# A change to a kernel

A Trainium2 kernel in raw Bass. Each change is traced through the code before it is run; then its result is given, and at the end why.

## The inputs

From the reference program:

~~~python
kernel_name = 'mk_early_fusion_d2_tok_img1024_r4_3ce176'
~~~

The reference program's inputs, by name, type and shape:

~~~text
x: float32 [8, 64, 256, 4]
txt: float32 [8, 32, 256]
L0_tok_Wq_w: float32 [64, 64]
L0_tok_Wq_b: float32 [64]
L0_tok_Wk_w: float32 [64, 64]
L0_tok_Wk_b: float32 [64]
L0_tok_Wv_w: float32 [64, 64]
L0_tok_Wv_b: float32 [64]
L0_tok_w_bias: float32 [256, 256]
L0_tok_out_w: float32 [256, 256]
L0_tok_out_b: float32 [256]
L0_tok_ln_g: float32 [256]
L0_tok_ln_b: float32 [256]
L0_tok_local_mask: bool [256, 256]
L0_attn_W_Q: float32 [512, 256]
L0_attn_W_K: float32 [512, 256]
L0_attn_W_V: float32 [512, 256]
L0_attn_W_g_w: float32 [512, 256]
L0_attn_W_g_b: float32 [512]
L0_attn_W_O: float32 [256, 512]
L0_attn_decay_log: float32 [8]
L0_ffn_weight: float32 [256, 256]
L1_attn_w_qkv: float32 [768, 256]
L1_attn_w_conv1: float32 [256]
L1_ffn_gate_w: float32 [8, 256]
L1_ffn_W1: float32 [8, 384, 256]
L1_ffn_W2: float32 [8, 256, 192]
L1_ffn_Ws1: float32 [768, 256]
L1_ffn_Ws2: float32 [256, 384]
~~~

## The kernel

This version passes the check below. Parts that the changes do not touch are left out, as marked.

~~~python
import itertools
from contextlib import ExitStack
import concourse.bass as bass
from concourse import mybir
F32 = mybir.dt.float32
F32R = mybir.dt.float32r
BF16 = mybir.dt.bfloat16
U8 = mybir.dt.uint8
U32 = mybir.dt.uint32
ALU = mybir.AluOpType
ACT = mybir.ActivationFunctionType
AX = mybir.AxisListType
P = 128
B, F, L, H0 = 8, 64, 256, 4
TXT = 32
D = 256
T = L + TXT
NT = 3
TP = NT * P
ROWS = (P, P, TXT)
NQ = P // TXT
NI = B * T // P
NGR = NI // NT
HA, DK = 8, 64
QR = P // (HA // 2)
DA = HA * DK
E, HE, HS = 8, 192, 384
# ... lines 28 to 30 left out
ACT_POS, ACT_NEG = 7.0, 8.0
ROUND = 12582912.0
FC = D // P
WIDTHS = (T, T - P, 2 * TXT)
SCORE_COLS = sum(WIDTHS)
def ge(eng, sem, value):
    if isinstance(value, int) and value <= 0:
        return
    eng.wait_ge(sem, value)
class Steps:
    def __init__(self, eng, sem, start):
        self.eng, self.sem, self.n = eng, sem, start
    def __call__(self, ins):
        self.n = self.n + 1
        ins.then_inc(self.sem, 1)
        self.eng.wait_ge(self.sem, self.n)
def skewed(eng, step, between=(None,) * 4):
    second, third, last, end = (f or (lambda: None) for f in between)
# ... lines 49 to 64 left out
def token_mixer(nc, g, ins):
    with ExitStack() as ctx:
# ... lines 67 to 70 left out
        ps = g["ps"]
        hres = g["hres"]
        ident, gam = g["ident"], g["gam"]
# ... lines 74 to 96 left out
        tick = sb("a_tick", [P, 1])
# ... lines 98 to 226 left out
            def step(b, s1, s2, s3):
                if s1:
                    qkv_products(b + 2)
                if s3:
                    turn(b)
                if s2:
                    sums(b + 1)
                if s3:
                    project(b)
# ... lines 236 to 239 left out
        def _(act):
# ... lines 241 to 245 left out
            def decays():
# ... lines 247 to 250 left out
                for h in range(HA):
                    nc.scalar.activation(g["decay"][:, h, 0:T], agm[:], ACT.Exp,
                                         scale=lgam[:, h:h + 1]).then_inc(decay_set, 1)
# ... lines 254 to 265 left out
            def step(b, s1, s2, s3):
                if s3:
                    copy_yt(b)
                if s1:
                    exps(b + 2)
                if s3:
                    if isinstance(b, int) and b == 0:
                        act.wait_ge(attw_in, 16 * 4)
                    nc.scalar.copy(part_of(g["wa_hi"], b), part_of(stage, b)).then_inc(hi_done, 1)
# ... lines 275 to 327 left out
            def step(b, s1, s2, s3):
                if s1:
                    weigh(b + 2)
                if s2:
                    divide(b + 1)
                if s3:
                    norm(b)
# ... lines 335 to 340 left out
        def _(pool):
# ... lines 342 to 345 left out
            for i in range(2 * B, NI):
                first = (i - 2 * B) * NQ
# ... lines 348 to 357 left out
                nc.gpsimd.tensor_tensor(rstd[:], ve[:], g["mhalf"][:, 0:2].rearrange("p (t a) -> p t a", a=1),
                                        ALU.pow).then_inc(rstd_done, 1)
            def gain(b):
# ... lines 361 to 363 left out
                nc.gpsimd.tensor_tensor(hres[:, bass.ds(b * 2, 2), :] if not isinstance(b, int) else
                                        hres[:, b * 2:b * 2 + 2, :], hn[:], twice(lnb),
                                        ALU.add).then_inc(gain_steps, 1)
# ... lines 367 to 399 left out
def setup(nc, g):
    with ExitStack() as ctx:
# ... lines 402 to 404 left out
        def _(pool):
            nc.gpsimd.memset(g["mhalf"][:], -0.5)
            nc.gpsimd.memset(g["ident"][:], 0.0).then_inc(zeroed, 1)
# ... lines 408 to 411 left out
def norm_stats(nc, step, tiles, stats, mv, ve, tick, var_done, nmu=None):
    for t, tile in enumerate(tiles):
        last = nc.vector.bn_stats(stats[:, t, :], tile)
    step(last)
    nc.vector.memset(tick[:], 0.0)
    for t in range(len(tiles)):
        last = nc.vector.bn_aggr(mv[:, t, :], stats[:, t, :])
    step(last)
    if nmu is not None:
        nc.vector.tensor_scalar(nmu, mv[:, 0:len(tiles), 0:1], -1.0, None, ALU.mult)
    nc.vector.tensor_scalar(ve[:, 0:len(tiles)], mv[:, 0:len(tiles), 1:2], LN_EPS, None, ALU.add).then_inc(var_done, 1)
def text_rows(b):
    return slice(TXT * (b % NQ), TXT * (b % NQ) + TXT)
def text_tile(b):
    return 2 * B + b // NQ
# ... lines 427 to 434 left out
    step = Steps(dve, r["ln_steps"], 2 * b)
    tiles = [g["hres"][:, 2 * b + t, :] for t in range(2)]
    if starts(b):
        tiles.append(g["hres"][:, text_tile(b), :])
# ... lines 439 to 452 left out
def rows_norm(nc, g, act, b):
# ... lines 454 to 456 left out
    for t in range(NT if starts(b) else 2):
        last = nc.scalar.activation(r["xn"][:, t, :] if t < 2 else r["xn_text"][:],
                                    g["hres"][:, 2 * b + t if t < 2 else text_tile(b), :], ACT.Identity,
                                    bias=r["shift"][:, t, :], scale=r["rstd"][:, t, :])
    last.then_inc(r["xn_done"], 1)
def rows_turn(nc, g, pe, b):
    r, ps, ident = g["rows"], g["ps"], g["ident"]
# ... lines 464 to 468 left out
    for fc in range(FC):
        bank = rows_bank(b) + fc
# ... lines 471 to 474 left out
        mm = nc.tensor.transpose(ps[:, bank, L:T], xn_text[q, fc * P:(fc + 1) * P], ident[q, q])
    mm.then_inc(r["x_turned"], 1)
def rows_round(nc, g, act, b):
    r, n = g["rows"], rows_bank(b)
    act.wait_ge(r["x_turned"], b + 1)
    nc.scalar.copy(r["x_hi"][:, b % 2, :, 0:width(b)], g["ps"][:, n:n + 2, 0:width(b)]).then_inc(r["hi_done"], 1)
def rows_split(nc, g, dve, b):
    r, n = g["rows"], rows_bank(b)
    dve.wait_ge(r["hi_done"], b + 1)
    nc.vector.tensor_tensor(r["x_lo"][:, b % 2, :, 0:width(b)], g["ps"][:, n:n + 2, 0:width(b)],
                            r["x_hi"][:, b % 2, :, 0:width(b)].bitcast(F32), ALU.subtract).then_inc(r["lo_done"], 1)
def split_products(nc, out, x_hi, x_lo, w_hi, w_lo, start, stop):
    nc.tensor.matmul(out, x_hi, w_hi, start=start, stop=False)
    nc.tensor.matmul(out, x_hi, w_lo, start=False, stop=False)
    return nc.tensor.matmul(out, x_lo, w_hi, start=False, stop=stop)
def attention_and_ffn(nc, g, ins):
    with ExitStack() as ctx:
# ... lines 492 to 495 left out
        ps, hres, ident = g["ps"], g["hres"], g["ident"]
        wa_hi, wa_lo = g["wa_hi"], g["wa_lo"]
        x3, mine, agr, ags = g["x3"], g["mine"], g["agr"], g["ags"]
        NP = HA // 2
        NG = 3 * NP // 2
        AW = SCORE_COLS
        tick = g["rows"]["tick"]
# ... lines 503 to 515 left out
        y_hi = sb("b_y_hi", [P, NP, L], F32R)
        y_lo = sb("b_y_lo", [P, NP, L], F32R)
# ... lines 518 to 525 left out
        f_stats = sb("c_stats", [P, NT, 6])
        f_mv = sb("c_mv", [P, NT, 2])
        f_ve = sb("c_ve", [P, NT, 1])
        f_rstd = sb("c_rstd", [P, NT, 1])
        f_nmu = sb("c_nmu", [P, NT, 1])
        f_shift = sb("c_shift", [P, NT, 1])
        stats3 = sb("c_stats3", [P, NT, 6])
        mv3 = sb("c_mv3", [P, NT, 2])
        ve3 = sb("c_ve3", [P, NT, 1])
        rstd3 = sb("c_rstd3", [P, NT, 1])
        nmu3 = sb("c_nmu3", [P, NT, 1])
        shift3 = sb("c_shift3", [P, NT, 1])
        f_xn = sb("c_xn", [P, NT, D])
        f_hi = sb("c_x_hi", [P, NT * D], F32R)
        f_lo = sb("c_x_lo", [P, NT * D], F32R)
        am = sb("c_am", [P, NT])
        xsc = sb("c_xsc", [P, NT])
        xinv = sb("c_xinv", [P, NT])
        qm = sb("c_qm", [P, NT, D])
        qi = sb("c_qi", [P, NT, D], BF16)
        q_t = sb("c_q_t", [P, NT * D], F32R)
        junk = g["wo"][:, 0:NT, :]
# ... lines 548 to 563 left out
        identb, ub, roundc = g["identb"], g["ub"], g["roundc"]
# ... lines 565 to 588 left out
        wo_done = sem("b_wo_done")
        res_done = sem("b_res_done")
# ... lines 591 to 600 left out
        f_var_done = sem("c_var_done")
        f_rstd_done = sem("c_rstd_done")
        f_xn_done = sem("c_xn_done")
        f_turned = sem("c_x_turned")
        f_hi_done = sem("c_hi_done")
        f_lo_done = sem("c_lo_done")
        had_done = sem("c_had_done")
        q_steps = sem("c_q_steps")
        scaled = sem("c_scaled")
        inv_done = sem("c_inv_done")
        q_done = sem("c_q_done")
        q_turned = sem("c_q_turned")
        qt_done = sem("c_qt_done")
# ... lines 614 to 616 left out
        var3_done = sem("c_var3_done")
        rstd3_done = sem("c_rstd3_done")
        x3_done = sem("c_x3_done")
# ... lines 620 to 624 left out
        def qk_tiles(i):
            first = (NP, NP + 2, 0, 2)[i]
            return slice(first, first + 2)
# ... lines 628 to 631 left out
        def wo_count(b):
            return 2 * b + b // NQ
        def res_count(b):
# ... lines 635 to 653 stand in the diff
            for j in range(NP):
                sp.dma_start(bg[:, j:j + 1], g["W_g_b"].rearrange("(j p a) -> j p a", p=P, a=1)[j]
                             ).then_inc(bias_in, 16)
            for n, t in (("ffn_w", wf), ("hadamard", hraw), ("Wq1", wq1)):
                sp.dma_start(t, ins[n].rearrange("(c p) n -> p c n", p=P)).then_inc(w_in, 16)
            for c in range(FC):
                sp.dma_start(w1c[:, c:c + 1], ins["w_conv1"].rearrange("(c p a) -> c p a", p=P, a=1)[c]
                             ).then_inc(w_in, 16)
            for i, n in enumerate(("Wk1_t", "Wv1", "Wv1_t")):
                sp.dma_start(g["kv"][:, i], ins[n].rearrange("(c p) n -> p c n", p=P)).then_inc(kv_in, 16)
            sp.wait_ge(kv_in, 16 * 3)
            sp.wait_ge(y_done, NP * B)
            for e in range(E):
                sp.dma_start(g["w1raw"][:, :, e * 2 * HE:(e + 1) * 2 * HE],
                             ins["W1_t"][e].rearrange("(c p) n -> p c n", p=P)).then_inc(g["w1_in"], 16)
            sp.dma_start(g["w1raw"][:, :, E * 2 * HE:],
                         ins["Ws1_t"].rearrange("(c p) n -> p c n", p=P)).then_inc(g["w1_in"], 16)
        @block.tensor
        def _(pe):
            def tables():
                pe.wait_ge(pick_set, 4)
                nc.tensor.transpose(ps[:, 7, 0:P], pick[:], ident[:]).then_inc(tables_done, 1)
# ... lines 676 to 686 left out
            def value_rows(b, tiles):
                cols = slice(2 * DA, 3 * DA)
                for t in tiles:
                    rows = slice(t * P, t * P + P) if t < 2 else slice(T, T + P)
# ... lines 691 to 721 left out
            def denominators(b):
                pe.wait_ge(gate_read, 2 * b + 1)
                pe.wait_ge(qz_done, NP * (b + 1))
                for j in range(NP):
                    rows = slice(QR * j, QR * j + QR)
                    mm = nc.tensor.matmul(ps[rows, 7, 0:T], pick[:, rows], z[:, j, :], start=True, stop=True)
                mm.then_inc(den_done, 1)
            def spread_out(b):
                pe.wait_ge(gate_read, 2 * (b + 1))
                for half in range(2):
                    pe.wait_ge(rd_done, 2 * b + half + 1)
                    cols = slice(half * T // 2, (half + 1) * T // 2)
                    for j in (0, 2, 3):
                        rows = slice(QR * j, QR * j + QR)
# ... lines 736 to 745 left out
            def scores(b, j):
# ... lines 747 to 753 left out
                for s in range(NT):
                    m, n = ROWS[s], WIDTHS[s]
                    keys = slice(0, P) if s < 2 else text_rows(b)
                    for r in range(2):
                        rows = slice(DK * r, DK * r + DK)
# ... lines 759 to 763 left out
            def values(b, j):
# ... lines 765 to 769 left out
                for s in range(NT):
                    n = WIDTHS[s]
                    keys = slice(0, P) if s < 2 else text_rows(b)
# ... lines 773 to 780 left out
            def output(b, t):
                if b == 0 and t == 0:
                    pe.wait_ge(tables_done, 4)
# ... lines 784 to 790 stand in the diff
                pe.wait_ge(h2_done, b)
                for j in range(NP):
                    mm = split_products(nc, ps[:, 2, 0:D], y_hi_text[:, j, :], y_lo_text[:, j, :],
                                        wo_hi[:, j, :], wo_lo[:, j, :], j == 0, j == NP - 1)
                mm.then_inc(wo_done, 1)
            def ffn_weights():
                pe.wait_ge(tern_ready, 1)
                turned = ps[:, 2, :].bitcast(BF16)
                for ic in range(FC):
                    for oc in range(FC):
                        mm = nc.tensor.transpose(turned[:, ic * D + oc * P:ic * D + oc * P + P],
                                                 tern[:, oc, ic * P:(ic + 1) * P], identb[:])
# ... lines 803 to 809 left out
            def turn_unit(u):
# ... lines 811 to 829 stand in the diff
                pe.wait_ge(q_done, u + 1)
# ... lines 831 to 846 stand in the diff
                pe.wait_ge(ag_done, u + 1)
                if u == 0:
                    pe.wait_ge(y_done, NP * B)
                for i in unit(u):
                    n = order.index(i)
                    nc.tensor.matmul(ps[text_rows(n), 7, 0:D], ags[:, i, :], x3[:, i, :], start=n < NQ,
                                     stop=n >= NI - NQ)
            for b in steps:
                u = b - 1
                if is_batch(b):
                    scores(b, 1)
                    values(b, 0)
# ... lines 859 to 879 stand in the diff
                    if is_batch(b + 1):
# ... lines 881 to 888 left out
                if is_batch(b):
# ... lines 890 to 897 stand in the diff
                act.wait_ge(tables_done, 1)
                nc.scalar.copy(spread[:], ps[:, 7, 0:P]).then_inc(tables_done, 1)
# ... lines 900 to 909 left out
            def gates(b, i):
# ... lines 911 to 913 left out
                for k in range(2):
                    j = 2 * i + k
                    last = nc.scalar.activation(sg[:, j, :], ps[:, group(NP + i) + k, 0:T], ACT.Sigmoid,
                                                bias=bg[:, j:j + 1])
                last.then_inc(gate_read, 1)
            def copy_v(b):
                act.wait_ge(v_done, v_count(b) + 1)
                ge(act, num_done, NP * b)
                nc.scalar.copy(v[:], ps[:, 6:8, :]).then_inc(v_read, 1)
            def copy_v_text(b):
                act.wait_ge(v_done, v_count(b + 1))
                nc.scalar.copy(v_text[:], ps[:, 4, :]).then_inc(v_read, 1)
# ... lines 926 to 928 left out
            def round_y(b, j):
                act.wait_ge(y_done, NP * b + j + 1)
                if j == 0:
                    ge(act, wo_done, wo_count(b))
                nc.scalar.copy(y_hi[:, j, :], yt[:, j, 0:L]).then_inc(y_hi_done, 1)
            def round_y_text(b):
                nc.scalar.copy(y_hi_text[:, :, text_rows(b)], yt[:, :, L:T]).then_inc(y_hi_done, 1)
# ... lines 936 to 971 stand in the diff
                if 2 <= b + 2 < B:
# ... lines 973 to 979 stand in the diff
                    round_y_text(b)
                if 1 <= b + 2 < B:
                    round_x(b + 2)
                if n == 0:
# ... lines 984 to 990 stand in the diff
                    exps(n, 1)
                    if starts(n):
# ... lines 993 to 1005 stand in the diff
                    nc.scalar.copy(tern_t, ps[:, 2, :].bitcast(BF16)[:, 0:FC * D].rearrange(
                        "p (c f) -> p c f", c=FC)).then_inc(ternt_ready, 1)
# ... lines 1008 to 1013 stand in the diff
            for r in range(2):
                rows = slice(r * DK, (r + 1) * DK)
                last = nc.vector.tensor_copy(gpair[rows, :],
                                             g["gam"][rows, :].rearrange("p (j r) -> p j r", r=2)[:, :, r])
# ... lines 1018 to 1033 left out
            def split_y(b):
# ... lines 1035 to 1037 left out
                nc.vector.tensor_tensor(y_lo[:], yt[:, :, 0:L], y_hi[:].bitcast(F32), ALU.subtract).then_inc(y_lo_done, 1)
# ... lines 1039 to 1043 left out
            def phi(b, i):
                dve.wait_ge(exp_done, NP * b + i + 1)
                nc.vector.scalar_tensor_tensor(out=qk[:, qk_tiles(i), 0:T], in0=ex[:, i % 2], scalar=1.0,
                                               in1=qk[:, qk_tiles(i), 0:T], op0=ALU.min,
                                               op1=ALU.add).then_inc(phi_done, 1)
# ... lines 1049 to 1058 left out
            def invert(b):
                step = Steps(dve, den_steps, b)
                dve.wait_ge(den_done, b + 1)
                ge(dve, spread_done, 3 * b)
                step(nc.vector.tensor_scalar(rd[:], ps[:, 7, 0:T], ATT_EPS, None, ALU.add))
                for half in range(2):
                    cols = slice(half * T // 2, (half + 1) * T // 2)
                    nc.vector.reciprocal(rd[:, cols], rd[:, cols]).then_inc(rd_done, 1)
            def divide(b):
# ... lines 1068 to 1070 left out
                dve.wait_ge(spread_done, 3 * b + 3)
                s = sg[:, 0:NP:2, :]
# ... lines 1073 to 1084 stand in the diff
                nc.vector.tensor_tensor(r, ps[:, 2, 0:D], r, ALU.add).then_inc(res_done, 1)
            def ffn_weights():
                dve.wait_ge(w_in, 16 * (3 + FC))
                dve.wait_ge(pool_prep, 1)
                nc.vector.memset(roundc[:], ROUND)
                step = Steps(dve, prep, 0)
                for q in range(NQ):
                    nc.vector.tensor_copy(g["fold"][text_rows(q), :], ident[text_rows(q), text_rows(q)])
                nc.vector.tensor_copy(identb[:], ident[:])
                step(nc.vector.tensor_reduce(wabs[:], wf, AX.X, ALU.add, apply_absolute_value=True))
                step(nc.vector.tensor_scalar(wsc[:], wabs[:], 1.0 / D, 1e-5, ALU.mult, ALU.max))
                for s, f in enumerate((0.5, -0.5)):
# ... lines 1097 to 1101 left out
                for c in range(FC):
                    last = nc.vector.scalar_tensor_tensor(out=tern[:, c, :], in0=wf[:, c, :], scalar=wlim[:, c, 0:1],
                                                          in1=tneg[:, c, :], op0=ALU.is_gt, op1=ALU.subtract)
                last.then_inc(tern_ready, 1)
                for c in range(FC):
                    nc.vector.tensor_scalar(diag[:, c, :], ident[:], wsc[:, c:c + 1], None, ALU.mult)
                    last = nc.vector.tensor_scalar(w1b[:, c, :], ones, w1c[:, c:c + 1], None, ALU.mult)
                    last.then_inc(pool_prep, 1)
            def ffn_split():
# ... lines 1111 to 1113 left out
                step = Steps(dve, ternt_ready, 1)
                step(nc.vector.tensor_tensor(tern_t, tern_t, wrow.rearrange(
                    "p (a f) -> p a f", a=1).to_broadcast([P, FC, D]), ALU.mult))
                step(nc.vector.tensor_copy(tw_hi, tern_t))
# ... lines 1118 to 1170 stand in the diff
            for b in steps:
                u, n = b - 1, b + 1
# ... lines 1173 to 1179 stand in the diff
                    take(b, 1)
                if 2 <= b + 2 < B:
                    rows_sums(nc, g, dve, b + 2)
# ... lines 1183 to 1197 stand in the diff
                if is_batch(n):
                    phi(n, 0)
                if is_batch(b):
# ... lines 1201 to 1246 stand in the diff
                nc.gpsimd.memset(mine[:, 0:2 * B, :], 0.0)
                nc.gpsimd.memset(text, 1.0).then_inc(mine_set, 1)
# ... lines 1249 to 1254 left out
                nc.gpsimd.affine_select(out=text, in_=text, compare_op=ALU.is_ge, fill=0.0, base=TXT - 1,
                                        pattern=[[-P, NI - 2 * B], [TXT, B]], channel_multiplier=-1).then_inc(mine_set, 1)
# ... lines 1257 to 1267 stand in the diff
                    for j in range(NP // 2):
                        pool.wait_ge(z_done, NP * n + j + 1)
                        nc.gpsimd.tensor_tensor(z[:, j, :], z[:, j, :], qk[:, j, 0:T], ALU.mult).then_inc(qz_done, 1)
                if b == -1:
                    pool.wait_ge(tables_done, 2)
                    nc.gpsimd.tensor_copy(wo_hi[:], g["wo"][:]).then_inc(tables_done, 1)
                    pool.wait_ge(tables_done, 3)
# ... lines 1275 to 1280 stand in the diff
            return ctx.enter_context(nc.sbuf_tensor(name, shape, dt))
        def sem(name):
            return ctx.enter_context(nc.semaphore(name))
        ps, hres, ident, x3 = g["ps"], g["hres"], g["ident"], g["x3"]
# ... lines 1285 to 1297 left out
        junk = sb("e_junk", [P, 4, D])
# ... lines 1299 to 1325 left out
        def columns(bank):
            return ps[:, bank, 0:FC * B].rearrange("p (c a b) -> p c a b", c=FC, a=1).to_broadcast([P, FC, NQ, B])
        block = ctx.enter_context(nc.Block())
        @block.sync
        def _(sp):
            sp.dma_start(g["gate"][:], ins["gate_t"].rearrange("(c p) n -> p c n", p=P)).then_inc(later_in, 16)
            for e in range(E):
                sp.dma_start(g["w2"][:, :, e, :],
                             ins["W2_t"][e].rearrange("(c p) n -> p c n", p=HE // 2)).then_inc(later_in, 16)
            sp.dma_start(g["ws2"][:], ins["Ws2_t"].rearrange("(c p) n -> p c n", p=P)).then_inc(later_in, 16)
# ... lines 1336 to 1348 left out
        def spread_of(i):
            bank, half = (i // 2, 0) if i < 2 * B else (i - 2 * B + B // 2, 1)
# ... lines 1351 to 1415 left out
        def _(act):
            def round_w1(b):
                nc.scalar.copy(part_of(g["w1_hi"], b), part_of(g["w1raw"], b)).then_inc(w_rounded, 1)
# ... lines 1419 to 1435 left out
        def _(dve):
# ... lines 1437 to 1439 left out
            nc.vector.tensor_copy(in_strips(acol), columns(5)).then_inc(sums_read, 1)
            dve.wait_ge(pe_done, 1)
            nc.vector.tensor_reduce(mx[:, 0:1], ps[:, 4, 0:D], AX.X, ALU.max, negate=True).then_inc(dve_done, 1)
            dve.wait_ge(act_done, 1)
            nc.vector.reciprocal(rs[:, 0:1], su[:, 0:1]).then_inc(dve_done, 1)
            dve.wait_ge(pe_done, 2)
            nc.vector.tensor_copy(in_strips(attn_t), columns(5)).then_inc(dve_done, 1)
            nc.vector.tensor_tensor(zero[:], agr[:], agr[:], ALU.subtract).then_inc(dve_done, 1)
# ... lines 1448 to 1450 left out
            for i in range(NI):
# ... lines 1452 to 1454 left out
                nc.vector.tensor_tensor_reduce(junk[:, i % 4, :], x3[:, i, :], spread_of(i), 1.0, 0.0,
                                               ALU.mult, ALU.add, score[:, i:i + 1]).then_inc(scored, 1)
# ... lines 1457 to 1461 left out
            nc.vector.tensor_reduce(mx[0:B, 1:2], ps[0:B, 7, 0:T], AX.X, ALU.max, negate=True).then_inc(dve_done, 1)
            dve.wait_ge(act_done, 3)
            nc.vector.reciprocal(rs[0:B, 1:2], su[0:B, 1:2]).then_inc(dve_done, 1)
            dve.wait_ge(dve_done, 7)
            nc.vector.tensor_scalar(diag[:], ident[0:B, 0:B], rs[0:B, 1:2], None, ALU.mult).then_inc(dve_done, 1)
# ... lines 1467 to 1474 left out
            nc.vector.reciprocal(rtok[:], tok[:]).then_inc(dve_done, 1)
# ... lines 1476 to 1480 left out
            nc.vector.tensor_copy(in_strips(px), columns(6)).then_inc(dve_done, 1)
# ... lines 1482 to 1499 left out
NB = 2 * B * T // P + E * (P - 1) // P
def top_two(nc, step, score, bufs):
    n = score.shape[1]
    mx, ex, p, c, one, two, rank = bufs
# ... lines 1504 to 1520 left out
def mixture(nc, g, out):
    with ExitStack() as ctx:
# ... lines 1523 to 1526 left out
        ps, hres, ident = g["ps"], g["hres"], g["ident"]
        w1_hi, w1_lo, w2, ws2 = g["w1_hi"], g["w1_lo"], g["w2"], g["ws2"]
        x_rows = nc.dram_tensor("x_rows", (P * NI, D), F32, kind="Internal").ap()
        y_rows = nc.dram_tensor("y_rows", (1 + 2 * P * NI + P * NB, D), F32, kind="Internal").ap()
# ... lines 1531 to 1535 left out
        PART = 2 * NI // 6
# ... lines 1537 to 1539 left out
        def place(n, rows=P):
# ... lines 1541 to 1545 left out
        tick = sb("d_tick", [P, 1])
# ... lines 1547 to 1562 left out
        both = sb("r_both", [P, NI, E])
# ... lines 1564 to 1582 left out
        parts = place(10, 2 * NB)
# ... lines 1584 to 1617 left out
        steps = sem("r_steps")
# ... lines 1619 to 1625 left out
        e_hi_done = sem("f_hi_done")
# ... lines 1627 to 1641 left out
        def _(sp):
# ... lines 1643 to 1646 left out
            def fetch(i):
                rows = y_rows[1:1 + 2 * NI * P].rearrange("(k i p) f -> p i k f", k=2, p=P)
# ... lines 1649 to 1665 left out
        def _(pe):
# ... lines 1667 to 1687 left out
            def shared_hidden(k):
                b, i = k // NC, k % NC
                bank = 2 + 2 * (k % 2)
# ... lines 1691 to 1922 left out
            def slots():
                dve.wait_ge(counted, 1)
                step(V.tensor_copy(cnt[:], ps[:, 1, 0:NI * E].rearrange("p (i e) -> p e i", e=E)))
                step(V.tensor_tensor_scan(cum[:].rearrange("p e i -> p (e i)"), keep[:].rearrange("p e i -> p (e i)"),
                                          cnt[:].rearrange("p e i -> p (e i)"), 0.0, ALU.mult, ALU.add))
                step(V.tensor_scalar(nblk[:], cum[:, :, NI - 1], float(P - 1), None, ALU.add))
                whole(nblk[:], nblk[:])
                step(V.tensor_tensor_scan(bend[:], ones[:, 0:E], nblk[:], 0.0, ALU.mult, ALU.add))
                step(V.tensor_tensor(base[:], bend[:], nblk[:], ALU.subtract))
                step(V.tensor_scalar(base[:], base[:], float(P), None, ALU.mult))
                yield
                step(V.tensor_tensor(cum[:], cum[:], cnt[:], ALU.subtract))
                step(V.tensor_tensor(cum[:], cum[:], base[:].rearrange("p (e a) -> p e a", a=1).to_broadcast([P, E, NI]),
                                     ALU.add))
                step(V.tensor_tensor(slot[:], ps[:, 0, 0:NI * E].rearrange("p (i e) -> p i e", e=E),
                                     cum[:].rearrange("p e i -> p i e"), ALU.add))
                yield
                for k in range(2):
                    step(V.tensor_tensor(cc[:], pick[k][:], slot[:], ALU.mult))
                    step(V.tensor_reduce(sk[:, k, :], cc[:], AX.X, ALU.add))
                whole(blk[:], sk[:])
                step(V.scalar_tensor_tensor(out=row[:], in0=blk[:], scalar=-float(P), in1=sk[:],
                                            op0=ALU.mult, op1=ALU.add))
# ... lines 1946 to 2124 left out
            "ps": ctx.enter_context(nc.psum_tensor("ps", [P, 8, 512], F32)),
            "hres": sb("hres", [P, NI, D]),
            "ident": sb("ident", [P, P]),
            "mhalf": sb("mhalf", [P, 8]),
            "x3": sb("x3", [P, NI, D]),
# ... lines 2130 to 2137 left out
            "ub": sb("f_ub", [P, D]),
            "identb": sb("identb", [P, P], BF16),
            "roundc": sb("roundc", [P, 1]),
# ... lines 2141 to 2194 left out
    ins = {n[3:]: nc.dram_tensor(n, a.shape, mybir.dt.from_np(a.dtype), kind="ExternalInput").ap()
           for n, a in arrays.items()}
# ... lines 2197 to 2204 left out
~~~

## The check

Each version is built for the chip and then run in the instruction-level simulator with its race detector on. The run must end, and the outputs must be finite and agree with the reference within bounds. A version can fail by a data race, a semaphore race, a deadlock, NaN or inf, wrong values, a read of memory that it has not written, or a refusal by the build. The simulator fills memory that was never written with NaN and refuses most reads of bytes that still belong to an earlier tile. The race detector takes semaphore waits and drains, with what follows from them, as order. Queue order serves between TensorE's matmuls and transposes, except in the row-tile case below; on another engine it does not order a compute instruction's write after an earlier compute instruction's read, whatever the distance. It also counts as data races, when nothing orders them, two engines on one PSUM bank and 32-partition quadrant, reads included; two matmuls from different row tiles of one tiling mode into one bank and quadrant; and two Pool instructions in which different Q7 cores both read or both write the same 16 partitions, the cores being counted from each operand's start partition. A wait on an engine's compute instruction covers its earlier compute instructions. Most reads of SBUF or PSUM bytes last written under another tensor's name are refused, padding included.

## Change 1, to the kernel above

~~~diff
--- before.py
+++ after.py
@@ -635,19 +635,40 @@
             return b + b // NQ
         def bank(j):
             return 4 * (j % 2)
+        LAST = B - 1
+        parts = range(LAST, LAST + NT)
+        last_tiles = (2 * LAST, 2 * LAST + 1, text_tile(LAST))
         def unit(u):
+            if u >= LAST:
+                return [last_tiles[u - LAST]]
             return [2 * u, 2 * u + 1] + ([text_tile(u)] if ends(u) else [])
-        def turned_rows(n):
-            return ps[:, 2:4, :].rearrange("p k c -> p (k c)")[:, 0:n * D].rearrange("p (c r) -> p c r", c=FC)
-        def tile_rows(n):
-            return ps[:, 2:4, :].rearrange("p k c -> p (k c)")[:, 0:n * D].rearrange("p (t f) -> p t f", t=n)
-        def of_unit(t, n):
-            return t[:, 0:n * D].rearrange("p (c r) -> p c r", c=FC)
-        q_turn = ps[:, 2, :].bitcast(BF16)
+        def slots(u):
+            return slice(u - LAST, u - LAST + 1) if u >= LAST else slice(0, len(unit(u)))
+        def columns(u, first):
+            n = len(unit(u)) * D
+            if u >= LAST:
+                return ps[:, first[u - LAST], 0:n]
+            return ps[:, 2:4, :].rearrange("p k c -> p (k c)")[:, 0:n]
+        def turned_rows(u):
+            return columns(u, (0, 1, 4)).rearrange("p (c r) -> p c r", c=FC)
+        def tile_rows(u):
+            return columns(u, (5, 3, 6)).rearrange("p (t f) -> p t f", t=len(unit(u)))
+        def of_unit(t, u):
+            s = slots(u)
+            return t[:, s.start * D:s.stop * D].rearrange("p (c r) -> p c r", c=FC)
+        def q_turn(u):
+            bank = (0, 1, 4)[u - LAST] if u >= LAST else 2
+            return ps[:, bank, :].bitcast(BF16)[:, 0:len(unit(u)) * D]
+        def out_rows(b, t):
+            return ps[:, 3, 0:D] if b == LAST and t else ps[:, 6, t * D:t * D + D]
+        def whole_units(u):
+            return min(u, LAST)
         def is_batch(b):
             return 0 <= b < B
-        order = [i for u in range(B) for i in unit(u)]
-        steps = range(-2, B + 3)
+        def is_unit(u):
+            return 0 <= u < LAST
+        order = [i for u in range(LAST + NT) for i in unit(u)]
+        steps = range(-2, B)
         block = ctx.enter_context(nc.Block())
         @block.sync
         def _(sp):
@@ -784,7 +805,7 @@
                 pe.wait_ge(y_lo_done, b + 1)
                 rows = slice(t * P, t * P + P)
                 for j in range(NP):
-                    mm = split_products(nc, ps[:, 6, t * D:t * D + D], y_hi[:, j, rows], y_lo[:, j, rows],
+                    mm = split_products(nc, out_rows(b, t), y_hi[:, j, rows], y_lo[:, j, rows],
                                         wo_hi[:, j, :], wo_lo[:, j, :], j == 0, j == NP - 1)
                 mm.then_inc(wo_done, 1)
             def output_text(b):
@@ -811,19 +832,17 @@
                 pe.wait_ge(f_xn_done, u + 1)
                 if u == 0:
                     pe.wait_ge(rows_read, 2)
-                n = len(unit(u))
                 for fc in range(FC):
-                    for t in range(n):
-                        mm = nc.tensor.transpose(turned_rows(n)[:, fc, t * P:(t + 1) * P],
-                                                 f_xn[:, t, fc * P:(fc + 1) * P], ident[:])
+                    for t in range(len(unit(u))):
+                        mm = nc.tensor.transpose(turned_rows(u)[:, fc, t * P:(t + 1) * P],
+                                                 f_xn[:, slots(u)][:, t, fc * P:(fc + 1) * P], ident[:])
                 mm.then_inc(f_turned, 1)
             def rotate(u):
                 pe.wait_ge(f_lo_done, u + 1)
-                n = len(unit(u))
-                for t in range(n):
+                for t in range(len(unit(u))):
                     for fc in range(FC):
                         for k, x in enumerate((f_hi, f_lo)):
-                            mm = nc.tensor.matmul(tile_rows(n)[:, t, :], of_unit(x, n)[:, fc, t * P:(t + 1) * P],
+                            mm = nc.tensor.matmul(tile_rows(u)[:, t, :], of_unit(x, u)[:, fc, t * P:(t + 1) * P],
                                                   had[:, fc, :], start=fc + k == 0, stop=fc + k == 2)
                 mm.then_inc(had_done, 1)
             def turn_q(u):
@@ -831,16 +850,15 @@
                 n = len(unit(u))
                 for fc in range(FC):
                     for t in range(n):
-                        mm = nc.tensor.transpose(q_turn[:, (fc * n + t) * P:(fc * n + t + 1) * P],
-                                                 qi[:, t, fc * P:(fc + 1) * P], identb[:])
+                        mm = nc.tensor.transpose(q_turn(u)[:, (fc * n + t) * P:(fc * n + t + 1) * P],
+                                                 qi[:, slots(u)][:, t, fc * P:(fc + 1) * P], identb[:])
                 mm.then_inc(q_turned, 1)
             def ternary(u):
                 pe.wait_ge(qt_done, u + 1)
-                n = len(unit(u))
-                for t in range(n):
+                for t in range(len(unit(u))):
                     for fc in range(FC):
                         for k, w in enumerate((tw_hi, tw_lo)):
-                            mm = nc.tensor.matmul(tile_rows(n)[:, t, :], of_unit(q_t, n)[:, fc, t * P:(t + 1) * P],
+                            mm = nc.tensor.matmul(tile_rows(u)[:, t, :], of_unit(q_t, u)[:, fc, t * P:(t + 1) * P],
                                                   w[:, fc, :], start=fc + k == 0, stop=fc + k == 2)
                 mm.then_inc(ff_done, 1)
             def agent_sums(u):
@@ -859,21 +877,18 @@
                     scores(b, 2)
                     values(b, 1)
                     scores(b, 3)
-                if is_batch(u):
+                if is_unit(u):
                     turn_unit(u)
                 if is_batch(b):
                     values(b, 2)
                     values(b, 3)
                 if 2 <= b + 2 < B:
                     turn_x(b + 2)
-                if is_batch(u):
+                if is_unit(u):
                     rotate(u)
-                if b == B:
-                    for n in range(B - 2):
-                        agent_sums(n)
                 if is_batch(b + 1):
                     projections(b + 1)
-                elif is_batch(u):
+                elif is_unit(u):
                     turn_q(u)
                     ternary(u)
                 if is_batch(b):
@@ -890,8 +905,23 @@
                     output(b, 1)
                     if ends(b):
                         output_text(b)
-            agent_sums(B - 2)
-            agent_sums(B - 1)
+            one, two, three = parts
+            turn_unit(one)
+            turn_unit(two)
+            rotate(one)
+            turn_unit(three)
+            rotate(two)
+            agent_sums(0)
+            agent_sums(1)
+            rotate(three)
+            turn_q(one)
+            ternary(one)
+            turn_q(two)
+            ternary(two)
+            turn_q(three)
+            ternary(three)
+            for u in (*range(2, LAST), *parts):
+                agent_sums(u)
         @block.scalar
         def _(act):
             def tables():
@@ -936,36 +966,32 @@
             def unit_norm(u):
                 act.wait_ge(f_rstd_done, 2 * u + 2)
                 for t, i in enumerate(unit(u)):
-                    last = nc.scalar.activation(f_xn[:, t, :], hres[:, i, :], ACT.Identity,
-                                                bias=f_shift[:, t, :], scale=f_rstd[:, t, :])
+                    last = nc.scalar.activation(f_xn[:, slots(u)][:, t, :], hres[:, i, :], ACT.Identity,
+                                                bias=f_shift[:, slots(u)][:, t, :], scale=f_rstd[:, slots(u)][:, t, :])
                 last.then_inc(f_xn_done, 1)
             def round_unit(u):
                 act.wait_ge(f_turned, u + 1)
-                n = len(unit(u))
-                nc.scalar.copy(of_unit(f_hi, n), turned_rows(n)).then_inc(f_hi_done, 1)
+                nc.scalar.copy(of_unit(f_hi, u), turned_rows(u)).then_inc(f_hi_done, 1)
             def scaled_rows(u):
                 act.wait_ge(inv_done, u + 1)
-                n = len(unit(u))
-                for t in range(n):
-                    last = nc.scalar.activation(qm[:, t, :], tile_rows(n)[:, t, :], ACT.Identity,
-                                                bias=roundc[:], scale=xinv[:, t:t + 1])
+                for t in range(len(unit(u))):
+                    last = nc.scalar.activation(qm[:, slots(u)][:, t, :], tile_rows(u)[:, t, :], ACT.Identity,
+                                                bias=roundc[:], scale=xinv[:, slots(u)][:, t:t + 1])
                 last.then_inc(scaled, 1)
             def copy_q(u):
                 act.wait_ge(q_turned, u + 1)
-                n = len(unit(u))
-                nc.scalar.copy(of_unit(q_t, n), q_turn[:, 0:n * D].rearrange("p (c r) -> p c r", c=FC)
-                               ).then_inc(qt_done, 1)
+                nc.scalar.copy(of_unit(q_t, u), q_turn(u).rearrange("p (c r) -> p c r", c=FC)).then_inc(qt_done, 1)
             def agent_norm(u):
                 act.wait_ge(rstd3_done, 2 * u + 2)
                 for t, i in enumerate(unit(u)):
                     last = nc.scalar.activation(x3[:, i, :], hres[:, i, :], ACT.Identity,
-                                                bias=shift3[:, t, :], scale=rstd3[:, t, :])
+                                                bias=shift3[:, slots(u)][:, t, :], scale=rstd3[:, slots(u)][:, t, :])
                 last.then_inc(x3_done, 1)
             for b in steps:
                 u, n = b - 1, b + 1
                 if is_batch(b):
                     round_y(b, 0)
-                if is_batch(u):
+                if is_unit(u):
                     unit_norm(u)
                 if is_batch(b):
                     round_y(b, 1)
@@ -973,7 +999,7 @@
                     rows_norm(nc, g, act, b + 2)
                 if is_batch(b):
                     round_y(b, 2)
-                if is_batch(u):
+                if is_unit(u):
                     round_unit(u)
                 if is_batch(b):
                     round_y(b, 3)
@@ -984,7 +1010,7 @@
                     tables()
                 if is_batch(n):
                     exps(n, 0)
-                if is_batch(u):
+                if is_unit(u):
                     scaled_rows(u)
                 if is_batch(n):
                     copy_v(n)
@@ -993,13 +1019,13 @@
                         copy_v_text(n)
                     exps(n, 2)
                     exps(n, 3)
-                if is_batch(u):
+                if is_unit(u):
                     copy_q(u)
                 if is_batch(n):
                     gates(n, 0)
                     gates(n, 1)
                     nc.scalar.activation(warm[:], g["gam"][:, 0:1], ACT.Exp)
-                if is_batch(u - 1):
+                if is_unit(u - 1):
                     agent_norm(u - 1)
                 if b == -1:
                     act.wait_ge(tern_turned, 1)
@@ -1008,6 +1034,22 @@
                     act.wait_ge(rows_done, 1)
                     nc.scalar.copy(wrow, ps[:, 3, 0:D]).then_inc(rows_read, 1)
                     nc.scalar.copy(ub[:], ps[:, 3, D:2 * D]).then_inc(rows_read, 1)
+            one, two, three = parts
+            unit_norm(one)
+            unit_norm(two)
+            round_unit(one)
+            agent_norm(LAST - 1)
+            round_unit(two)
+            unit_norm(three)
+            scaled_rows(one)
+            round_unit(three)
+            scaled_rows(two)
+            copy_q(one)
+            scaled_rows(three)
+            copy_q(two)
+            copy_q(three)
+            for u in parts:
+                agent_norm(u)
         @block.vector
         def _(dve):
             step = Steps(dve, pick_set, 0)
@@ -1073,12 +1115,13 @@
                 nc.vector.tensor_tensor(s, ps[:, 4:6, 0:T], s, ALU.mult).then_inc(sg_done, 1)
                 s = sg[:, 1, :].rearrange("p (h c) -> p h c", h=2)
                 nc.vector.tensor_tensor(s, ps[:, 4:6, T:T + T // 2], s, ALU.mult).then_inc(sg_done, 1)
+            def residual_tile(b, t):
+                r = hres[:, 2 * b + t, :]
+                return nc.vector.tensor_tensor(r, out_rows(b, t), r, ALU.add)
             def residual(b):
                 dve.wait_ge(wo_done, wo_count(b) + 2)
-                for t in range(2):
-                    r = hres[:, 2 * b + t, :]
-                    ins = nc.vector.tensor_tensor(r, ps[:, 6, t * D:t * D + D], r, ALU.add)
-                ins.then_inc(res_done, 1)
+                residual_tile(b, 0)
+                residual_tile(b, 1).then_inc(res_done, 1)
             def residual_text(b):
                 dve.wait_ge(wo_done, wo_count(b + 1))
                 r = hres[:, text_tile(b), :]
@@ -1118,53 +1161,53 @@
                 nc.vector.tensor_tensor(tw_lo, tern_t, tw_hi.bitcast(F32), ALU.subtract)
             def unit_sums(u):
                 step = Steps(dve, f_ln_steps, 2 * u)
-                dve.wait_ge(res_done, res_count(u + 1))
-                ge(dve, f_rstd_done, 2 * u)
-                norm_stats(nc, step, [hres[:, i, :] for i in unit(u)], f_stats, f_mv, f_ve, tick, f_var_done,
-                           f_nmu[:, 0:len(unit(u))])
+                dve.wait_ge(res_done, res_count(u + 1) if u < LAST else res_count(LAST) + 1 + u - LAST)
+                ge(dve, f_rstd_done, 2 * whole_units(u))
+                norm_stats(nc, step, [hres[:, i, :] for i in unit(u)], f_stats[:, slots(u)], f_mv[:, slots(u)],
+                           f_ve[:, slots(u)], tick, f_var_done, f_nmu[:, slots(u)])
             def split_unit(u):
                 dve.wait_ge(f_hi_done, u + 1)
-                n = len(unit(u))
-                nc.vector.tensor_tensor(of_unit(f_lo, n), turned_rows(n), of_unit(f_hi, n).bitcast(F32),
+                nc.vector.tensor_tensor(of_unit(f_lo, u), turned_rows(u), of_unit(f_hi, u).bitcast(F32),
                                         ALU.subtract).then_inc(f_lo_done, 1)
+            q_step = Steps(dve, q_steps, 0)
             def scale(u):
-                step = Steps(dve, q_steps, 3 * u)
+                step = q_step
                 dve.wait_ge(had_done, u + 1)
-                n = len(unit(u))
-                step(nc.vector.tensor_reduce(am[:, 0:n], tile_rows(n), AX.X, ALU.max, apply_absolute_value=True))
-                step(nc.vector.tensor_scalar(xsc[:, 0:n], am[:, 0:n], 1e-5, 1.0 / ACT_POS, ALU.max, ALU.mult))
-                nc.vector.reciprocal(xinv[:, 0:n], xsc[:, 0:n]).then_inc(inv_done, 1)
+                s = slots(u)
+                step(nc.vector.tensor_reduce(am[:, s], tile_rows(u), AX.X, ALU.max, apply_absolute_value=True))
+                step(nc.vector.tensor_scalar(xsc[:, s], am[:, s], 1e-5, 1.0 / ACT_POS, ALU.max, ALU.mult))
+                nc.vector.reciprocal(xinv[:, s], xsc[:, s]).then_inc(inv_done, 1)
             def quantise(u):
-                step = Steps(dve, q_steps, 3 * u + 2)
+                step = q_step
                 dve.wait_ge(scaled, u + 1)
-                n = len(unit(u))
-                step(nc.vector.tensor_scalar(qm[:, 0:n], qm[:, 0:n], ROUND + ACT_POS, ROUND - ACT_NEG, ALU.min, ALU.max))
-                nc.vector.tensor_scalar(qi[:, 0:n], qm[:, 0:n], ROUND, None, ALU.subtract).then_inc(q_done, 1)
+                s = slots(u)
+                step(nc.vector.tensor_scalar(qm[:, s], qm[:, s], ROUND + ACT_POS, ROUND - ACT_NEG, ALU.min, ALU.max))
+                nc.vector.tensor_scalar(qi[:, s], qm[:, s], ROUND, None, ALU.subtract).then_inc(q_done, 1)
             def add(u):
                 dve.wait_ge(ff_done, u + 1)
-                n = len(unit(u))
                 for t, i in enumerate(unit(u)):
                     r = hres[:, i, :]
-                    last = nc.vector.scalar_tensor_tensor(out=r, in0=tile_rows(n)[:, t, :], scalar=xsc[:, t:t + 1],
-                                                          in1=r, op0=ALU.mult, op1=ALU.add)
+                    last = nc.vector.scalar_tensor_tensor(out=r, in0=tile_rows(u)[:, t, :],
+                                                          scalar=xsc[:, slots(u)][:, t:t + 1], in1=r,
+                                                          op0=ALU.mult, op1=ALU.add)
                 last.then_inc(h2_done, 1)
             def agent_norm_sums(u):
                 step = Steps(dve, ln3_steps, 2 * u)
                 dve.wait_ge(h2_done, u + 1)
-                ge(dve, rstd3_done, 2 * u)
-                norm_stats(nc, step, [hres[:, i, :] for i in unit(u)], stats3, mv3, ve3, tick, var3_done,
-                           nmu3[:, 0:len(unit(u))])
+                ge(dve, rstd3_done, 2 * whole_units(u))
+                norm_stats(nc, step, [hres[:, i, :] for i in unit(u)], stats3[:, slots(u)], mv3[:, slots(u)],
+                           ve3[:, slots(u)], tick, var3_done, nmu3[:, slots(u)])
             def agents(u):
                 dve.wait_ge(x3_done, u + 1)
                 for t, i in enumerate(unit(u)):
-                    last = nc.vector.tensor_tensor_reduce(junk[:, t, :], x3[:, i, :], ub[:], 1.0, 0.0,
+                    last = nc.vector.tensor_tensor_reduce(junk[:, slots(u)][:, t, :], x3[:, i, :], ub[:], 1.0, 0.0,
                                                           ALU.mult, ALU.add, agr[:, i:i + 1])
                 last.then_inc(agr_done, 1)
                 dve.wait_ge(agr_done, u + 1)
                 if u == 0:
                     dve.wait_ge(mine_set, 3)
                 for i in unit(u)[::2]:
-                    n = 2 if i < 2 * B else 1
+                    n = 2 if i + 1 in unit(u) else 1
                     last = nc.vector.tensor_tensor(ags[:, i:i + n, 0:B], mine[:, i:i + n, :], agr[:, i:i + n].rearrange(
                         "p (i a) -> p i a", a=1).to_broadcast([P, n, B]), ALU.mult)
                 last.then_inc(ag_done, 1)
@@ -1173,7 +1216,7 @@
                 if is_batch(b):
                     mask(b, 1)
                     take(b, 0)
-                if is_batch(u):
+                if is_unit(u):
                     unit_sums(u)
                 if is_batch(b):
                     mask(b, 2)
@@ -1183,15 +1226,15 @@
                 if is_batch(b):
                     mask(b, 3)
                     take(b, 2)
-                if is_batch(u):
+                if is_unit(u):
                     split_unit(u)
                 if is_batch(b):
                     take(b, 3)
-                if is_batch(u - 1):
+                if is_unit(u - 1):
                     agent_norm_sums(u - 1)
                 if 1 <= b + 2 < B:
                     rows_split(nc, g, dve, b + 2)
-                if is_batch(u):
+                if is_unit(u):
                     scale(u)
                 if b == -1:
                     ffn_weights()
@@ -1201,46 +1244,69 @@
                     split_y(b)
                 if is_batch(n):
                     phi(n, 1)
-                if is_batch(u):
+                if is_unit(u):
                     quantise(u)
                 if is_batch(n):
                     phi(n, 2)
-                if is_batch(u - 2):
+                if is_unit(u - 2):
                     agents(u - 2)
                 if is_batch(n):
                     phi(n, 3)
                 if b == 0:
                     ffn_split()
-                if is_batch(u):
+                if is_unit(u):
                     add(u)
                 if is_batch(n):
                     invert(n)
                     mask(n, 0)
                     divide(n)
-                if is_batch(b):
+                if is_unit(b):
                     residual(b)
                     if ends(b):
                         residual_text(b)
+            one, two, three = parts
+            for t, u in enumerate((one, two)):
+                dve.wait_ge(wo_done, wo_count(LAST) + 1 + t)
+                residual_tile(LAST, t).then_inc(res_done, 1)
+                unit_sums(u)
+            agent_norm_sums(LAST - 1)
+            residual_text(LAST)
+            unit_sums(three)
+            split_unit(one)
+            split_unit(two)
+            scale(one)
+            agents(LAST - 2)
+            split_unit(three)
+            scale(two)
+            quantise(one)
+            scale(three)
+            quantise(two)
+            quantise(three)
+            agents(LAST - 1)
+            for u in parts:
+                add(u)
+                agent_norm_sums(u)
+            for u in parts:
+                agents(u)
         @block.gpsimd
         def _(pool):
-            def powers(out, in_, n):
-                return nc.gpsimd.tensor_tensor(out[:, 0:n], in_[:, 0:n], g["mhalf"][:, 0:n].rearrange(
+            def powers(out, in_, s):
+                return nc.gpsimd.tensor_tensor(out[:, s], in_[:, s], g["mhalf"][:, s].rearrange(
                     "p (t a) -> p t a", a=1), ALU.pow)
             def unit_root(u):
-                n = len(unit(u))
+                s = slots(u)
                 pool.wait_ge(f_var_done, u + 1)
-                ge(pool, f_xn_done, u)
-                powers(f_rstd, f_ve, n).then_inc(f_rstd_done, 1)
+                ge(pool, f_xn_done, whole_units(u))
+                powers(f_rstd, f_ve, s).then_inc(f_rstd_done, 1)
                 pool.wait_ge(f_rstd_done, 2 * u + 1)
-                nc.gpsimd.tensor_tensor(f_shift[:, 0:n], f_nmu[:, 0:n], f_rstd[:, 0:n], ALU.mult
-                                        ).then_inc(f_rstd_done, 1)
+                nc.gpsimd.tensor_tensor(f_shift[:, s], f_nmu[:, s], f_rstd[:, s], ALU.mult).then_inc(f_rstd_done, 1)
             def agent_root(u):
-                n = len(unit(u))
+                s = slots(u)
                 pool.wait_ge(var3_done, u + 1)
-                ge(pool, x3_done, u)
-                powers(rstd3, ve3, n).then_inc(rstd3_done, 1)
+                ge(pool, x3_done, whole_units(u))
+                powers(rstd3, ve3, s).then_inc(rstd3_done, 1)
                 pool.wait_ge(rstd3_done, 2 * u + 1)
-                nc.gpsimd.tensor_tensor(shift3[:, 0:n], nmu3[:, 0:n], rstd3[:, 0:n], ALU.mult).then_inc(rstd3_done, 1)
+                nc.gpsimd.tensor_tensor(shift3[:, s], nmu3[:, s], rstd3[:, s], ALU.mult).then_inc(rstd3_done, 1)
             def masks():
                 text = mine[:, 2 * B:NI, :]
                 nc.gpsimd.memset(ags[:], 0.0)
@@ -1257,11 +1323,11 @@
             nc.gpsimd.memset(ones, 1.0).then_inc(pool_prep, 1)
             for b in steps:
                 u, n = b - 1, b + 1
-                if is_batch(u):
+                if is_unit(u):
                     unit_root(u)
                 if 2 <= b + 2 < B:
                     rows_root(nc, g, pool, b + 2)
-                if is_batch(u - 1):
+                if is_unit(u - 1):
                     agent_root(u - 1)
                 if is_batch(n):
                     pool.wait_ge(phi_done, NP * n + 3)
@@ -1275,6 +1341,13 @@
                     nc.gpsimd.tensor_tensor(wo_lo[:], g["wo"][:], wo_hi[:].bitcast(F32), ALU.subtract
                                             ).then_inc(tables_done, 1)
                     masks()
+            one, two, three = parts
+            unit_root(one)
+            unit_root(two)
+            agent_root(LAST - 1)
+            unit_root(three)
+            for u in parts:
+                agent_root(u)
 def agent_attention(nc, g, ins):
     with ExitStack() as ctx:
         def sb(name, shape, dt=F32):
~~~

### Trace

1. Inventory, in diff order.
- Helpers: `LAST` = 7, `parts` = 7, 8, 9, `last_tiles` = (14, 15, 17). New `slots`, `columns`, `out_rows`, `whole_units`, `is_unit`; `steps` is now -2..7.
- PE: `output` goes through `out_rows`, so batch 7 tile 1 moves to bank 3. `turn_unit`, `rotate`, `turn_q` and `ternary` take banks by unit. `agent_sums` moves to a new epilogue.
- ACT: sliced `f_xn`, `f_hi`, `qm`, `q_t`, and an epilogue.
- Vector: per-tile residual, sliced statistics, a shared `q_step`, a new `n` in `agents`, and an epilogue.
- Pool: sliced powers, `whole_units` in two waits, and an epilogue.

2. Coverage of units. In the loop u = b-1 ends at 6, `is_unit(u - 1)` ends at 5 and `is_unit(u - 2)` at 4. Each epilogue then supplies agent norm sums, root and norm for 6, and `agents(LAST - 2)` = 5 and `agents(LAST - 1)` = 6, then 7, 8, 9. Units 0..6 are pairs, except unit 3 = [6, 7, 16]. `order` ends 14, 15, 17 as before, so `start=n < NQ` falls in units 0 and 1 and `stop` still covers n = 14..17. The PE epilogue sums 0, 1, then 2..6, then 7..9, each once and with ascending n.

3. Residual counts. `wo_count(7)` = 15. The Vector waits are 16, 17 and, through `residual_text`, `wo_count(8)` = 18; PE gives those from `output(7,0)`, `output(7,1)` and `output_text(7)`. `unit_sums` waits for `res_count(LAST) + 1 + u - LAST`. Line 635 shows `b + b // NQ`, under a def in the printed context, so this is 8 + 1 = 9, then 10 and 11. The loop residuals for b = 0..6 give 7 plus one text tile, 8; the three new increments give 9, 10, 11. They agree.

4. Does `output(7, 1)` in bank 3 meet another reader? Unit 6 has two tiles: `columns` takes 512 words, bank 2 only. Unit 3 last reached bank 3, steps earlier. `output` waits for `y_lo_done` 8, which follows the Vector's takes of batch 7. `residual_tile(7, 0)` reads bank 6 while PE writes bank 3, then `output_text` writes bank 2 while the Vector reads bank 3. Before, t = 0 and t = 1 shared bank 6, and an early read there would have collided; the move prevents this. `output_text` has `h2_done` >= 7, after `add(6)` read bank 2.

5. Turn banks 0, 1, 4. The last writers are scores of batch 7: `bank(j)` is 0 for j = 2 and 4 for j = 3. The bodies of `scores`, `values` and `mask` are left out in part, so which wait in `values` covers the mask is not printed. However, `turn_unit(7)` has `f_xn_done` >= 8, whose chain runs through ACT, Pool `f_rstd_done` 16 and Vector `f_var_done` 8. That instruction stands after every mask and take of batch 7, and a wait covers earlier instructions. ACT reads of those banks for batch 7's projections came before its scores. Banks 0, 1 and 4 are free.

6. Tile banks 5, 3, 6. `rotate(8)` writes bank 3 after `f_lo_done` 9; `split_unit(8)` follows `residual_tile(7, 1)`. `rotate(9)` writes bank 6 after `f_lo_done` 10, past `residual_tile(7, 0)`. `rotate(7)` writes bank 5 after `f_lo_done` 8. `turn_q(7)` reuses bank 0 after `q_done` 8, which follows `scaled` 8, hence both round and split reads. `ternary(7)` reuses bank 5 after `qt_done` 8; `scaled_rows(7)` and `scale(7)` came earlier. In the mixed stretch ACT reads bank 5 (`scaled_rows(7)`) while the Vector reads bank 1, 4 or 3. `scaled_rows(8)` on bank 3 needs `inv_done` 9, after the Vector's reduce there. `agent_sums` uses bank 7 alone, after `y_done` 32. No pair shares a bank unordered.

7. Statistics slots. Could `unit_sums(8)` overwrite something still read, with its wait stuck at 2*7 = 14? Unit 8 writes slot 1, last read by Pool for unit 6, and `f_rstd_done` 14 closes it. Unit 9 writes slot 2, last used by unit 3. `f_mv` readers precede `f_var_done` 7, which Pool had waited on before giving 14. In Pool, `unit_root(7)` and `(8)` overwrite `f_rstd` slots 0 and 1 after `f_xn_done` >= 7, so after `unit_norm(6)` and, through it, Pool's own shift. The `rstd3` side has `x3_done` >= 7 for 7..9 and the same argument. All Pool operands start at partition 0.

8. Data buffers.
- `f_xn` slots 0 and 1: last reader `turn_unit(6)`, waited on by `round_unit(6)`.
- `f_hi`: `f_turned` 8 stands after `rotate(6)`, which itself waited for the split.
- `f_lo`: `had_done` 7 in `scale(6)`.
- `qm`: `inv_done` 8 follows `quantise(6)` on the Vector.
- `qi`: `ff_done` 7 in `add(6)`, after PE's transposes.
- `q_t`: `q_turned` 8 comes after `ternary(6)`.
- `xsc`: `add(6)` reads it; `agent_norm_sums(6)` waits `h2_done` 7 before `scale(7)`.
- `xinv`: `scaled` 7 in `quantise(6)`.
- `junk` and `agr`: each `agents` waits on `agr_done`.

9. `q_step` order. The old counts 3u and 3u+2 assumed scale and quantise alternate. The epilogue runs scale 7, scale 8, quantise 7, scale 9. The shared object counts in issue order: 21 after unit 6, 23, 25, 26, 28, 29, 30. Only the Vector's prints touch it. `f_ln_steps` and `ln3_steps` keep unit order, so 14, 16, 18 hold.

10. Cycle search. The Vector reaches `split_unit(7)` needing `f_hi_done` 8: ACT needs `f_turned` 8, PE needs `f_xn_done` 8, Pool needs `f_var_done` 8, already given. ACT's `agent_norm(6)` needs `agent_root(6)`, fed by `agent_norm_sums(6)` with `h2_done` 7. `unit_norm(9)` needs `unit_sums(9)`, before any split. PE's `rotate(7)` needs split 7; `turn_unit(9)` needs ACT past `round_unit(8)`, available. Vector `split_unit(9)` needs `round_unit(9)`, behind `scaled_rows(7)`, which needs `inv_done` 8 from `scale(7)`, issued earlier. `rotate(9)` follows, then `scale(9)`. `quantise(9)` needs `scaled_rows(9)`, behind `copy_q(7)`, which needs `turn_q(7)` after `rotate(9)`. `ternary(8)` needs `copy_q(8)`, after `scaled_rows(9)`, with no wait back. `add` and the agent stages run in sequence. No cycle.

11. Shapes and legality. Single units give [P,1,256] tiles, `am[:, s]` [P,1], and `of_unit` [P,2,128] at columns 0, 256, 512. `q_turn` holds 256 bf16 columns from a bank start, and the transposes' 128-column runs are even and 4-byte aligned, as the Trainium skill's PSUM page requires. Each matmul stays within one bank. `agents` gives n = 1 for 14, 15, 17 and 16, and n = 2 for pairs. The local `bank` inside `q_turn` hides the function only there. Nothing new is allocated.

12. Weighing. The counts, slots and banks all close on printed waits. The riskiest new access is `output(7, 1)` into bank 3 together with `rotate(8)` there; `f_lo_done` 9, after `residual_tile(LAST, 1)`, closes it. The remaining risk lies in the left-out score and value lines. The forecast is that the version passes.

Verdict before the run: it passes the check (chance of passing: 88 in 100).

### Result

The version passed the check. It also gave the right result on a Trainium2 chip.

## Why change 1 passed

A near version failed with a data race:

~~~text
PsumBankConflict: PSUM bank conflict (core 0): DVE READ(ps) and the earlier PE WRITE(ps) both use PSUM bank 6, partitions 0-31, and nothing orders them: the earlier instruction is PE instruction #1769 and engine DVE is only synchronized with PE instructions through #1757.
Prior Instruction I-2634 :  PE Matmult out=[dt.float32@ps_set+3328:[[4096, 128], [1, 256]]] in=[dt.float32r@b_wo_hi_set+768:[[1024, 128], [1, 256]], dt.float32r@b_y_lo_set+896:[[1024, 128], [1, 128]]] start_tensor_calc=False stop_tensor_calc=True tile_size=(128, 128) tile_position=(0, 0)  update:S[b_wo_done]++1
[cut]
~~~

From that version to this one:

~~~diff
--- before.py
+++ after.py
@@ -660,4 +660,6 @@
             bank = (0, 1, 4)[u - LAST] if u >= LAST else 2
             return ps[:, bank, :].bitcast(BF16)[:, 0:len(unit(u)) * D]
+        def out_rows(b, t):
+            return ps[:, 3, 0:D] if b == LAST and t else ps[:, 6, t * D:t * D + D]
         def whole_units(u):
             return min(u, LAST)
@@ -804,5 +806,5 @@
                 rows = slice(t * P, t * P + P)
                 for j in range(NP):
-                    mm = split_products(nc, ps[:, 6, t * D:t * D + D], y_hi[:, j, rows], y_lo[:, j, rows],
+                    mm = split_products(nc, out_rows(b, t), y_hi[:, j, rows], y_lo[:, j, rows],
                                         wo_hi[:, j, :], wo_lo[:, j, :], j == 0, j == NP - 1)
                 mm.then_inc(wo_done, 1)
@@ -1116,5 +1118,5 @@
             def residual_tile(b, t):
                 r = hres[:, 2 * b + t, :]
-                return nc.vector.tensor_tensor(r, ps[:, 6, t * D:t * D + D], r, ALU.add)
+                return nc.vector.tensor_tensor(r, out_rows(b, t), r, ALU.add)
             def residual(b):
                 dve.wait_ge(wo_done, wo_count(b) + 2)
@@ -1168,6 +1170,7 @@
                 nc.vector.tensor_tensor(of_unit(f_lo, u), turned_rows(u), of_unit(f_hi, u).bitcast(F32),
                                         ALU.subtract).then_inc(f_lo_done, 1)
+            q_step = Steps(dve, q_steps, 0)
             def scale(u):
-                step = Steps(dve, q_steps, 3 * u)
+                step = q_step
                 dve.wait_ge(had_done, u + 1)
                 s = slots(u)
@@ -1176,5 +1179,5 @@
                 nc.vector.reciprocal(xinv[:, s], xsc[:, s]).then_inc(inv_done, 1)
             def quantise(u):
-                step = Steps(dve, q_steps, 3 * u + 2)
+                step = q_step
                 dve.wait_ge(scaled, u + 1)
                 s = slots(u)
~~~

The weakest place is the new per-tile residual of the last batch. The Vector waits only for `wo_count(LAST) + 1 + t`, which is 16 for tile 0, and then reads bank 6. PE goes straight on to `output(b, 1)`. The line that keeps this right is `return ps[:, 3, 0:D] if b == LAST and t else ps[:, 6, t * D:t * D + D]`: tile 1 goes to bank 3. For earlier batches both tiles stay in bank 6, where `residual` waits for `wo_count(b) + 2`.

The near version kept both tiles in bank 6. Its message names a PE write at `ps_set+3328` = 6·512 + 256, with `b_y_lo_set+896` = 3·256 + 128. That is the last matmul of `output(7, 1)`. One `output` call is 4·3 = 12 matmuls, so #1757 = 1769 − 12 is the last one of `output(7, 0)`, the only one the Vector had waited for. The reader is likely `residual_tile(LAST, 0)`, since the message prints no Vector operand.

The rule is in the message and the Trainium skill's PSUM page: two engines collide on a bank and quadrant even at disjoint columns. On a chip the skill gives `PSUM_COLLISION` and wrong data; the near version was not run there.

The trace in hindsight. The forecast was right. Step 4 decided it: it sees that with both tiles in bank 6 "an early read there would have collided", which the near version's message shows. Step 12 ranks bank 3 with `rotate(8)` first, but the printed `f_lo_done` wait closes that too. Step 6 is false in one detail: "while the Vector reads bank 1, 4 or 3". `scaled_rows(7)` waits for `inv_done` 8 from `scale(7)`, and `split_unit(8)`, the bank 1 read, is issued before it; `split_unit(9)`, the bank 4 read, needs `round_unit(9)`, behind `scaled_rows(7)`, and `scale(8)`, the bank 3 read, is issued after `split_unit(9)`, so neither meets it. Step 5 declares that the score and value bodies are left out, and step 3 reads `res_count` from its printed return line. The pass settles both for the checker.

To carry over. When a wait for a whole group is split into waits per tile, check whether the tiles share a PSUM bank and quadrant. A read released by the first tile can meet the matmuls of the next, even at disjoint columns.
